# Second layer norm and routing-logit row pipeline: token-tile copies moved from GpSimd to VectorE, the kept-row copy left alone on GpSimd, and the square root shifted one step later on ScalarE

A Trainium2 kernel in raw Bass, reviewed for correctness before it was run.

## The reference

~~~python
import numpy as np
import jax
import jax.numpy as jnp
def _softmax(x, axis=-1):
    return jax.nn.softmax(x, axis=axis)
def _gelu(x):
    return jax.nn.gelu(x, approximate=True)
def _silu(x):
    return jax.nn.silu(x)
def _sigmoid(x):
    return jax.nn.sigmoid(x)
def _layernorm(x, axis=-1, eps=1e-05):
    m = jnp.mean(x, axis=axis, keepdims=True)
    v = jnp.var(x, axis=axis, keepdims=True)
    return (x - m) / jnp.sqrt(v + eps)
def _scatter_add(tgt, idx, src, axis=0):
    return tgt.at[idx].add(src)
def _segment_sum(src, seg, n):
    return jax.ops.segment_sum(src, seg, n)
kernel_name = 'mk_vit_tower_cls_d1_tok_img512_r4_51b2c3'
def setup_inputs(seed: int=0):
    np.random.seed(seed)
    _w = jnp.asarray
    def _rec_inputs():
        import jax
        import jax.numpy as jnp
        _rk = jax.random.key(seed)
        x = -0.000356955 + 1 * jax.random.normal(jax.random.fold_in(_rk, 1), (64, 3, 96, 96), jnp.float32)
        cls_tok = 0.02 * jax.random.normal(jax.random.fold_in(_rk, 5), (1, 1, 128), jnp.float32)
        return (x, cls_tok)
    x, cls_tok = _rec_inputs()
    def _L0_tok_setup():
        import jax, jax.numpy as jnp
        import numpy as np
        key = jax.random.key(seed)
        k1, k2, k3 = jax.random.split(key, 3)
        B, C, H, W = (128, 3, 224, 224)
        E, p = (128, 16)
        K = C * p * p
        img = jax.random.normal(k1, (B, C, H, W), dtype=jnp.float32)
        w = jax.random.normal(k2, (E, K), dtype=jnp.float32) * (1.0 / np.sqrt(K))
        b = jax.random.normal(k3, (E,), dtype=jnp.float32)
        return {'img': img, 'w': w, 'b': b, 'patch_size': p}
    _L0_tok_all = _L0_tok_setup()
    _L0_tok_in = {k: v for k, v in _L0_tok_all.items() if k in ('w', 'b')}
    del _L0_tok_all
    def _L0_attn_setup():
        import jax, jax.numpy as jnp
        import numpy as np
        import math
        B, L, DIM, H = (2, 512, 128, 8)
        key = jax.random.key(seed)
        ks = jax.random.split(key, 8)
        s = 0.02
        return {'x': jax.random.normal(ks[0], (B, L, DIM), dtype=jnp.float32), 'Wq': jax.random.normal(ks[1], (DIM, DIM), dtype=jnp.float32) * s, 'Wk': jax.random.normal(ks[2], (DIM, DIM), dtype=jnp.float32) * s, 'Wv': jax.random.normal(ks[3], (DIM, DIM), dtype=jnp.float32) * s, 'Wb': jax.random.normal(ks[4], (H, DIM), dtype=jnp.float32) * s, 'mixing': jax.random.normal(ks[5], (H, DIM), dtype=jnp.float32) * 0.2, 'Wd': jax.random.normal(ks[6], (DIM, DIM), dtype=jnp.float32) * s, 'bd': jax.random.normal(ks[7], (DIM,), dtype=jnp.float32) * s}
    _L0_attn_all = _L0_attn_setup()
    _L0_attn_in = {k: v for k, v in _L0_attn_all.items() if k in ('Wq', 'Wk', 'Wv', 'Wb', 'mixing', 'Wd', 'bd')}
    del _L0_attn_all
    def _L0_ffn_setup():
        import jax, jax.numpy as jnp
        import numpy as np
        D_MODEL, N_GROUPS, N_EXPERTS = (128, 8, 8)
        TOP_K_L1, TOP_K_L2 = (2, 2)
        BATCH, SEQ = (2, 128)
        key = jax.random.key(seed)
        ks = jax.random.split(key, 6)
        d, G, E = (D_MODEL, N_GROUPS, N_EXPERTS)
        scale = 0.02
        x = jax.random.normal(ks[0], (BATCH, SEQ, d), dtype=jnp.float32)
        g1 = jax.random.normal(ks[1], (d, G), dtype=jnp.float32) * scale
        g2 = jax.random.normal(ks[2], (G, d, E), dtype=jnp.float32) * scale
        W1 = jax.random.normal(ks[3], (G, E, d, 2 * d), dtype=jnp.float32) * scale
        b1 = jnp.zeros((G, E, 2 * d), dtype=jnp.float32)
        W2 = jax.random.normal(ks[4], (G, E, 2 * d, d), dtype=jnp.float32) * scale
        b2 = jnp.zeros((G, E, d), dtype=jnp.float32)
        return {'x': x, 'g1': g1, 'g2': g2, 'W1': W1, 'b1': b1, 'W2': W2, 'b2': b2}
    _L0_ffn_all = _L0_ffn_setup()
    _L0_ffn_in = {k: v for k, v in _L0_ffn_all.items() if k in ('g1', 'g2', 'W1', 'b1', 'W2', 'b2')}
    del _L0_ffn_all
    return {'x': x, 'cls_tok': cls_tok, 'L0_tok_w': _L0_tok_in['w'], 'L0_tok_b': _L0_tok_in['b'], 'L0_attn_Wq': _L0_attn_in['Wq'], 'L0_attn_Wk': _L0_attn_in['Wk'], 'L0_attn_Wv': _L0_attn_in['Wv'], 'L0_attn_Wb': _L0_attn_in['Wb'], 'L0_attn_mixing': _L0_attn_in['mixing'], 'L0_attn_Wd': _L0_attn_in['Wd'], 'L0_attn_bd': _L0_attn_in['bd'], 'L0_ffn_g1': _L0_ffn_in['g1'], 'L0_ffn_g2': _L0_ffn_in['g2'], 'L0_ffn_W1': _L0_ffn_in['W1'], 'L0_ffn_b1': _L0_ffn_in['b1'], 'L0_ffn_W2': _L0_ffn_in['W2'], 'L0_ffn_b2': _L0_ffn_in['b2']}
def reference(x, cls_tok, L0_tok_w, L0_tok_b, L0_attn_Wq, L0_attn_Wk, L0_attn_Wv, L0_attn_Wb, L0_attn_mixing, L0_attn_Wd, L0_attn_bd, L0_ffn_g1, L0_ffn_g2, L0_ffn_W1, L0_ffn_b1, L0_ffn_W2, L0_ffn_b2):
    import jax
    import jax.numpy as jnp
    def _L0_tok_ref(img, w, b, patch_size):
        import jax, jax.numpy as jnp
        import numpy as np
        B, C, H, W = img.shape
        p = patch_size
        Hp, Wp = (H // p, W // p)
        S = Hp * Wp
        patches = img.reshape(B, C, Hp, p, Wp, p)
        patches = patches.transpose(0, 2, 4, 1, 3, 5).reshape(B, S, C * p * p)
        out = jnp.einsum('bsk,ek->bse', patches, w) + b
        return out
    def _L0_attn_ref(x, Wq, Wk, Wv, Wb, mixing, Wd, bd):
        import jax, jax.numpy as jnp
        import numpy as np
        import math
        B, L, DIM, H = (2, 512, 128, 8)
        b, l, d = x.shape
        h = mixing.shape[0]
        dh = d // h
        q = x @ Wq.T
        k = x @ Wk.T
        v = (x @ Wv.T).reshape(b, l, h, dh).transpose(0, 2, 1, 3)
        scores = jnp.einsum('bld,hd,bsd->bhls', q, mixing, k)
        cb = jnp.einsum('bsd,hd->bhs', x, Wb)
        scale = math.sqrt(d / h)
        scores = (scores + cb[:, :, None, :]) / scale
        probs = jax.nn.softmax(scores, axis=-1)
        ctx = jnp.einsum('bhls,bhsd->bhld', probs, v)
        ctx = ctx.transpose(0, 2, 1, 3).reshape(b, l, d)
        return ctx @ Wd.T + bd
    def _L0_ffn_ref(x, g1, g2, W1, b1, W2, b2):
        import jax, jax.numpy as jnp
        import numpy as np
        D_MODEL, N_GROUPS, N_EXPERTS = (128, 8, 8)
        TOP_K_L1, TOP_K_L2 = (2, 2)
        BATCH, SEQ = (2, 128)
        B, S, d = x.shape
        G, E = (g1.shape[1], g2.shape[2])
        xt = x.reshape(-1, d)
        logits1 = xt @ g1
        v1, i1 = jax.lax.top_k(logits1, TOP_K_L1)
        w1 = jax.nn.softmax(v1.astype(jnp.float32), axis=-1).astype(x.dtype)
        c1 = jnp.sum(jax.nn.one_hot(i1, G, dtype=x.dtype) * w1[..., None], axis=1)
        logits2 = jnp.einsum('td,gde->tge', xt, g2)
        v2, i2 = jax.lax.top_k(logits2, TOP_K_L2)
        w2 = jax.nn.softmax(v2.astype(jnp.float32), axis=-1).astype(x.dtype)
        c2 = jnp.sum(jax.nn.one_hot(i2, E, dtype=x.dtype) * w2[..., None], axis=2)
        h = jax.nn.relu(jnp.einsum('td,gedh->tgeh', xt, W1) + b1)
        y = jnp.einsum('tgeh,gehd->tged', h, W2) + b2
        group_out = jnp.einsum('tged,tge->tgd', y, c2)
        out = jnp.einsum('tgd,tg->td', group_out, c1)
        return out.reshape(B, S, d)
    h = _L0_tok_ref(x, L0_tok_w, L0_tok_b, 16)
    h = jnp.concatenate([jnp.broadcast_to(cls_tok, (h.shape[0], 1, h.shape[2])), h], axis=1)
    h = h + _L0_attn_ref(_layernorm(h, axis=-1), L0_attn_Wq, L0_attn_Wk, L0_attn_Wv, L0_attn_Wb, L0_attn_mixing, L0_attn_Wd, L0_attn_bd)
    h = h + _L0_ffn_ref(_layernorm(h, axis=-1), L0_ffn_g1, L0_ffn_g2, L0_ffn_W1, L0_ffn_b1, L0_ffn_W2, L0_ffn_b2)
    return h
_drawn_inputs = setup_inputs
def setup_inputs(seed=0):
    import zlib
    import numpy as np
    out = dict(_drawn_inputs(seed))
    spreads = {'L0_ffn_b1': (0.0, 0.8), 'L0_ffn_b2': (0.0, 0.1)}
    factors = {'cls_tok': 8.0,
     'L0_attn_Wq': 8.0,
     'L0_attn_Wk': 8.0,
     'L0_attn_Wb': 34.749,
     'L0_attn_mixing': 8.0,
     'L0_attn_bd': 3.27,
     'L0_ffn_W1': 3.643,
     'L0_ffn_W2': 2.752}
    for name, (base, spread) in spreads.items():
        noise = np.random.default_rng([zlib.crc32(name.encode()), seed]).standard_normal(out[name].shape)
        drawn = base * np.exp(spread * noise) if base else spread * noise
        out[name] = jnp.asarray(drawn.astype(out[name].dtype))
    for name, factor in factors.items():
        out[name] = (out[name] * factor).astype(out[name].dtype)
    return out
~~~

## The kernel before

This version passed the check below.

Parts that the change does not touch are left out, as marked.

~~~python
from contextlib import ExitStack
import concourse.bass as bass
from concourse import mybir
P = 128
IMAGES = 64
PATCHES = 36
TOK = PATCHES + 1
D = 128
K_CHUNKS = 3 * 16 * 16 // P
HEADS = 8
DH = D // HEADS
T = IMAGES * TOK
TILES = -(-T // P)
TP = TILES * P
LAST = T - (TILES - 1) * P
GROUP = 8
GROUPS_OF_IMAGES = IMAGES // GROUP
GP = GROUP * PATCHES
GT = GROUP * TOK
PAIRS = IMAGES // 2
PT = 2 * TOK
HS = HEADS * TOK
NG = 8
NE = 8
EXPERTS = NG * NE
HID = 2 * D
PICKS = 4
EXPERT_TILES = T * PICKS // P + EXPERTS
SLOTS = EXPERT_TILES * P
RING = 6
SPLITS = 3
XN_STORES = 4
EPS = 1e-5
SCALE = (D / HEADS) ** -0.5
MID = T // 2
LOW = -3.0e38
C_TOKW = 0
C_Q = C_TOKW + K_CHUNKS * P
C_K = C_Q + D
C_V = C_K + D
C_D = C_V + D
C_R = C_D + D
C_B = C_R + NG + EXPERTS
C_MIX = C_B + HEADS
C_B1 = C_MIX + HEADS
C_TOKB = C_B1 + 2 * EXPERTS
C_CLS = C_TOKB + 1
C_BD = C_CLS + 1
C_ALL = C_BD + 1
ALU = mybir.AluOpType
ACT = mybir.ActivationFunctionType
AX = mybir.AxisListType
# ... lines 53 to 57 left out
def build(nc, patches, small, w1_dram, w2_dram, b2_dram, out):
    assert T * PICKS % P == 0 and EXPERT_TILES % RING == 0 and PAIRS % 2 == 0 and GROUPS_OF_IMAGES % 2 == 0
    with ExitStack() as ctx:
        def sb(name, shape, dt=F32):
            return ctx.enter_context(nc.sbuf_tensor(name, shape, dt))
        def sem(name):
            return ctx.enter_context(nc.semaphore(name))
        bank = [ctx.enter_context(nc.psum_tensor(f"bank{i}", [P, 512], F32)) for i in range(8)]
        bias_dram = nc.dram_tensor("bias_dram", [SPLITS, HEADS, T], BF16, kind="Internal").ap()
        xn_dram = nc.dram_tensor("xn_dram", [TP, D], F32, kind="Internal").ap()
        y_dram = nc.dram_tensor("y_dram", [SLOTS, D], F32, kind="Internal").ap()
# ... lines 69 to 186 left out
        S = {n: sem(n) for n in """
# ... lines 188 to 192 left out
            xs_copied qs_copied km_done score_mm v_mm v_done maxed lessened exped summed inverted probs_done
            probs_turned pT_done context_mm ctx_copied context_turned ctxT_done project_mm h_added pads_done
            hs_copied h_turned h_rowed stat_done moments_done sd_done rstd_done xn_rowed xn_kept xn_turned xnT_done logit_mm logit_done
            route gap_ready exp_ready mask_ready rank_mm c_ready share_ready step_c ecol_ready erow_mm tiles_known
            onehot_done table_mm table_done rank_read
# ... lines 198 to 204 left out
        out_stored = [S["out_stored_a"], S["out_stored_b"]]
        def steps(eng, n, lag, step, ahead=0):
            first = (lag + 3) // 2 * 2
            last = n - ahead - (n - ahead - first) % 2
            for i in range(first):
                step(i, i % 2, i, n)
            if last > first:
                with_loop(eng, first, last, 2, lambda i: (step(i, 0, None, n), step(i + 1, 1, None, n)))
            for i in range(last, n + lag):
                step(i, i % 2, i, n)
# ... lines 215 to 217 left out
        def live(known, lag, n):
            return known is None or 0 <= known - lag < n
        def past(known, m):
            return known is None or known >= m
        def ahead_by_lag(eng, lags):
            for name, lag in lags.items():
                eng.sem_inc(S[name], lag)
        def expert_steps(eng, deep, apart, step):
            for j in range(apart * RING):
                step(j, j, j % RING, j // RING)
            with eng.Fori(apart, EXPERT_TILES // RING, 1) as turn:
                for slot in range(RING):
                    step(turn * RING + slot, None, slot, turn)
            for j in range(EXPERT_TILES, EXPERT_TILES + deep):
                step(j, j, j % RING, j // RING)
# ... lines 233 to 239 left out
        def _(sp):
            sp.dma_start(wp[:, :], small).then_inc(S["small_loaded"], 16)
            for g in range(2):
                sp.dma_start(x_sb[:, g], patches[g]).then_inc(x_loaded[g], 16)
            with sp.Fori(1, GROUPS_OF_IMAGES // 2, 1) as turn:
                g = turn * 2
                for r in range(2):
                    sp.wait_ge(x_loaded[r], g * 8)
                    sp.dma_start(x_sb[:, ds(g + r, 1)], patches[ds(g + r, 1)].rearrange("g p c n -> p g c n")
                                 ).then_inc(x_loaded[r], 16)
            sp.dma_start(b2[:, :], b2_dram).then_inc(S["b2_loaded"], 16)
            sp.wait_ge(S["bias_split"], GROUPS_OF_IMAGES + 2)
            for s in range(SPLITS):
                sp.dma_start(bias_dram[s], bias_parts[:, s]).then_inc(S["bias_stored"], 16)
            sp.wait_ge(S["bias_stored"], 16 * SPLITS)
            pieces = PAIRS // 2
            piece = EXPERTS * HID // pieces
            def load_weights(k):
                sp.dma_start(w1[:, ds(k * piece, piece)], w1_dram[:, ds(k * piece, piece)]).then_inc(S["w1_loaded"], 16)
                sp.dma_start(w2[:, ds(k * piece, piece)], w2_dram[:, ds(k * piece, piece)]).then_inc(S["w2_loaded"], 16)
            for r in range(2):
                sp.dma_start(bias_row[:, r].rearrange("s (h t) -> s h t", h=HEADS),
                             bias_dram[:, :, r * PT:(r + 1) * PT]).then_inc(bias_loaded[r], 16)
            load_weights(0)
            with sp.Fori(1, PAIRS // 2, 1) as turn:
                p = turn * 2
                for r in range(2):
                    sp.wait_ge(S["score_mm"], p + r - 1)
                    sp.dma_start(bias_row[:, r].rearrange("s (h t) -> s h t", h=HEADS),
                                 bias_dram[:, :, ds((p + r) * PT, PT)]).then_inc(bias_loaded[r], 16)
                load_weights(turn)
            per_store = -(-TILES // XN_STORES)
            for k in range(XN_STORES):
                a, b = k * per_store, min(TILES, (k + 1) * per_store)
                sp.wait_ge(S["xn_kept"], b + 2)
                sp.dma_start(xn_dram[a * P:b * P].rearrange("(i p) d -> p i d", p=P), xn_row[:, a:b]
                             ).then_inc(S["xn_stored"], 16)
            with sp.Fori(0, EXPERT_TILES // RING, 1) as turn:
                j = turn * RING
                for r in range(RING):
                    sp.wait_ge(S["y_done"], j + r + 1 + 2)
                    sp.dma_start(y_dram[ds((j + r) * P, P)], y_sb[:, r]).then_inc(y_stored[r], 16)
            rows = out.rearrange("b s d -> (b s) d")
            with sp.Fori(0, (TILES - 1) // 2, 1) as turn:
                i = turn * 2
                for r in range(2):
                    sp.wait_ge(S["acc_done"], i + r + 1)
                    sp.dma_start(rows[ds((i + r) * P, P)], acc[:, r]).then_inc(out_stored[r], 16)
            sp.wait_ge(S["acc_done"], TILES)
            sp.dma_start(rows[(TILES - 1) * P:T], acc[0:LAST, 0]).then_inc(out_stored[0], 16)
            sp.wait_ge(out_stored[0], 16 * (TILES // 2 + 1))
            sp.wait_ge(out_stored[1], 16 * (TILES // 2))
        @block.gpsimd
        def _(pool):
            g = nc.gpsimd
            g.memset(ident[:, :], 0.0)
            g.memset(earlier[:, :], 1.0)
            g.memset(tok_val[:, :], 0.0)
            g.memset(average[:, :], 1.0 / D).then_inc(S["pool_step"], 1)
            pool.wait_ge(S["pool_step"], 1)
            g.affine_select(out=ident[:, :], in_=ident[:, :], compare_op=ALU.not_equal, fill=1.0, base=0,
                            pattern=[[-1, P]], channel_multiplier=1).then_inc(S["pool_step"], 1)
            g.affine_select(out=earlier[:, :], in_=earlier[:, :], compare_op=ALU.is_gt, fill=0.0, base=0,
                            pattern=[[1, P]], channel_multiplier=-1)
            pool.wait_ge(S["pool_step"], 2)
            g.tensor_scalar(center[:, :], ident[:, :], 1.0 / D, None, ALU.subtract)
            g.memset(ones_b[:, :], 1.0)
            g.memset(ones_f[:, :], 1.0)
            g.memset(ctx_sb[:, :], 0.0)
            g.memset(eps[:, :], EPS)
            g.iota(iota8[:, :], pattern=[[1, NE]], base=0, channel_multiplier=0, allow_small_or_imprecise_dtypes=True)
            g.iota(iota_slot[:, :], pattern=[[1, P]], base=0, channel_multiplier=0, allow_small_or_imprecise_dtypes=True)
# ... lines 312 to 314 left out
            g.iota(tok_val[:, 0:TILES - 1], pattern=[[P, TILES - 1]], base=-MID, channel_multiplier=1,
                   allow_small_or_imprecise_dtypes=True)
            g.iota(tok_val[0:LAST, TILES - 1:TILES], pattern=[[P, 1]], base=(TILES - 1) * P - MID, channel_multiplier=1,
                   allow_small_or_imprecise_dtypes=True).then_inc(S["consts_made"], 1)
            mix = wp[:, C_MIX:C_MIX + HEADS].unsqueeze(2).to_broadcast([P, HEADS, TOK])
            def mix_keys(p, r):
                for a in range(2):
                    last = g.tensor_tensor(
                        km[:, r, a].rearrange("p (h s) -> p h s", h=HEADS),
                        kT[:, ds(p * PT + a * TOK, TOK)].unsqueeze(1).to_broadcast([P, HEADS, TOK]), mix, ALU.mult)
                last.then_inc(S["km_done"], 1)
            pool.wait_ge(S["bias_split"], GROUPS_OF_IMAGES + 2)
            pool.wait_ge(S["k_done"], GROUPS_OF_IMAGES + 2)
            mix_keys(0, 0)
            def attend(p, r, known, n):
                if known is None or known + 1 < n:
                    if past(known, 1):
                        pool.wait_ge(S["score_mm"], p)
                    mix_keys(p + 1, 1 - r)
                pool.wait_ge(S["inverted"], p + 1)
                e = e_sb[:, r, :, 0:TOK]
                g.tensor_tensor(e, e, inv_total[:, r].unsqueeze(2).to_broadcast([P, HEADS, TOK]), ALU.mult
                                ).then_inc(S["probs_done"], 1)
            steps(pool, PAIRS, 0, attend, ahead=1)
            pool.wait_ge(S["h_added"], PAIRS + 3)
            ahead_by_lag(pool, {"xn_kept": 2})
            def rows(i, r, known, n):
                if live(known, 0, n):
                    if past(known, 2):
                        pool.wait_ge(S["h_turned"], i - 1)
                    g.tensor_copy(hs[:, r], hT[:, ds(i * P, P)]).then_inc(S["hs_copied"], 1)
                if live(known, 2, n):
                    pool.wait_ge(S["xn_rowed"], i)
                    g.tensor_copy(xn_row[:, ds(i - 2, 1)].rearrange("p i d -> p (i d)"), xn_now[:, r]
                                  ).then_inc(S["xn_kept"], 1)
            steps(pool, TILES, 2, rows)
            pool.wait_ge(S["share_ready"], 1)
            n_c = [0]
            def link(ins):
                n_c[0] += 1
                ins.then_inc(S["step_c"], 1)
                pool.wait_ge(S["step_c"], n_c[0])
            def bc(a, shape):
                return a.to_broadcast(shape)
            sh2 = [share[:, 1, b, :].rearrange("p (i a) -> p i a", a=2).unsqueeze(3) for b in range(2)]
            link(g.tensor_tensor(sel, oh2[0], bc(sh2[0], [P, TILES, 2, NE]), ALU.mult))
            link(g.tensor_tensor(tmp_x, oh2[1], bc(sh2[1], [P, TILES, 2, NE]), ALU.mult))
            link(g.tensor_tensor(sel, sel, tmp_x, ALU.add))
            for a in range(2):
                sh1 = share[:, 0, a, 0:TILES].unsqueeze(2)
                link(g.tensor_tensor(sel[:, :, a], sel[:, :, a], bc(sh1, [P, TILES, NE]), ALU.mult))
            call = c_all.rearrange("p i (g e) -> p i g e", g=NG)
            link(g.tensor_tensor(call, bc(oh1[0].unsqueeze(3), [P, TILES, NG, NE]),
                                 bc(sel[:, :, 0].unsqueeze(2), [P, TILES, NG, NE]), ALU.mult))
            pool.wait_ge(S["rank_read"], 1)
            link(g.tensor_tensor(prod, bc(oh1[1].unsqueeze(3), [P, TILES, NG, NE]),
                                 bc(sel[:, :, 1].unsqueeze(2), [P, TILES, NG, NE]), ALU.mult))
            g.tensor_tensor(call, call, prod, ALU.add).then_inc(S["c_ready"], 1)
            pool.wait_ge(S["xn_stored"], 16 * XN_STORES)
            def gather(j, r, again):
                copied = j + r + 1 if not again else pool.to_reg(j + r + 1)
                pool.wait_ge(S["table_done"], 1)
                pool.wait_ge(S["idx_copied"], copied)
                g.indirect_dma_start(xg[:, r], None, xn_dram, bass.IndirectOffsetOnAxis(idx_now[:, r:r + 1], 0)
                                     ).then_inc(gathered[r], 16)
            for r in range(RING):
                gather(0, r, False)
            with pool.Fori(1, EXPERT_TILES // RING, 1) as turn:
                j = turn * RING
                for r in range(RING):
                    gather(j, r, True)
            for r in range(RING):
                pool.wait_ge(y_stored[r], 16 * (EXPERT_TILES // RING))
            def fetch(i, r, again):
                copied = i + 1 if not again else pool.to_reg(i + 1)
                pool.wait_ge(S["table_done"], 1)
                pool.wait_ge(S["pos_copied"], copied)
                for k in range(PICKS):
                    g.indirect_dma_start(y_got[:, r, k], None, y_dram,
                                         bass.IndirectOffsetOnAxis(pos_now[:, r, k:k + 1], 0)).then_inc(y_fetched[r], 16)
            fetch(0, 0, False)
            fetch(1, 1, False)
            with pool.Fori(1, (TILES - 1) // 2, 1) as turn:
                i = turn * 2
                fetch(i, 0, True)
# ... lines 400 to 402 left out
        def _(act):
            s = nc.scalar
            act.wait_ge(S["small_loaded"], 16)
            act.wait_ge(S["consts_made"], 1)
            ahead_by_lag(act, {"spread_done": 1, "q_done": 2})
            def embed(i, r, known, n):
                if live(known, 0, n):
                    act.wait_ge(S["embed_mm"], i + 1)
                    s.activation(hT[:, ds(i * GT, GT)].rearrange("p (b t) -> p b t", t=TOK)[:, :, 1:TOK],
                                 bank[0][:, 0:GP].rearrange("p (b t) -> p b t", t=PATCHES), ACT.Identity,
                                 bias=wp[:, C_TOKB:C_TOKB + 1]).then_inc(S["h_placed"], 1)
                if live(known, 2, n):
                    act.wait_ge(S["qk_mm"], i + 1)
                    s.activation(qT[:, ds((i - 2) * GT, GT)], bank[4][:, 0:GT], ACT.Copy, scale=SCALE
                                 ).then_inc(S["q_done"], 1)
                if live(known, 1, n):
                    act.wait_ge(S["var_mm"], i + 1)
                    s.activation(spread, bank[3][:, 0:GT], ACT.Sqrt, bias=eps[:, :]).then_inc(S["spread_done"], 1)
                if live(known, 0, n):
                    act.wait_ge(S["center_mm"], i + 1)
                    s.activation(squares, bank[1 + r][:, 0:GT], ACT.Square).then_inc(S["squared"], 1)
            steps(act, GROUPS_OF_IMAGES, 2, embed)
            ahead_by_lag(act, {"v_done": 1, "pT_done": 1, "ctxT_done": 3})
            def attend(p, r, known, n):
                if live(known, 3, n):
                    act.wait_ge(S["context_turned"], p + 1)
                    s.activation(ctxT[:, :].rearrange("p (a t) -> p a t", a=2),
                                 bank[6][:, 0:P].rearrange("p (a t) -> p a t", a=2)[:, :, 0:TOK], ACT.Copy
                                 ).then_inc(S["ctxT_done"], 1)
                if live(known, 1, n):
                    act.wait_ge(S["v_mm"], p + 1)
                    s.activation(v_sb[:, 1 - r], bank[2][:, 0:2 * D].rearrange("p (a d) -> p a d", a=2), ACT.Copy
                                 ).then_inc(S["v_done"], 1)
                    act.wait_ge(S["probs_turned"], p + 1)
                    s.activation(pT[:, 1 - r],
                                 bank[3][:, :].rearrange("p (h a t) -> p h a t", h=4, a=2)[:, :, :, 0:TOK],
                                 ACT.Copy).then_inc(S["pT_done"], 1)
                if live(known, 0, n):
                    act.wait_ge(S["lessened"], p + 1)
                    s.activation(e_sb[:, r, :, 0:TOK], e_sb[:, r, :, 0:TOK], ACT.Exp).then_inc(S["exped"], 1)
            steps(act, PAIRS, 3, attend)
            act.wait_ge(S["h_added"], PAIRS + 3)
            ahead_by_lag(act, {"xnT_done": 2, "logit_done": 3})
            def rows(i, r, known, n):
                if live(known, 0, n):
                    act.wait_ge(S["h_turned"], i + 1)
                    s.activation(h_tok[:, ds(i, 1)].rearrange("p i d -> p (i d)"), bank[r][:, 0:P], ACT.Copy
                                 ).then_inc(S["h_rowed"], 1)
                if live(known, 2, n):
                    act.wait_ge(S["xn_turned"], i + 1)
                    s.activation(xnT2[:, r], bank[2 + r][:, 0:P], ACT.Copy).then_inc(S["xnT_done"], 1)
                if live(known, 0, n):
                    act.wait_ge(S["moments_done"], i + 1)
                    s.activation(sd2[:, r:r + 1], moments[:, r, 1:2], ACT.Sqrt, bias=eps[:, :]).then_inc(S["sd_done"], 1)
                if live(known, 3, n):
                    act.wait_ge(S["logit_mm"], i + 1)
                    s.activation(logits[:, ds(i - 3, 1)].rearrange("p i e -> p (i e)"),
                                 bank[5 - r][:, 0:NG + EXPERTS], ACT.Copy).then_inc(S["logit_done"], 1)
            steps(act, TILES, 3, rows)
            act.wait_ge(S["gap_ready"], 1)
            s.activation(egap, gap, ACT.Exp).then_inc(S["exp_ready"], 1)
            act.wait_ge(S["tiles_known"], 1)
            ahead_by_lag(act, {"relu_done": 1, "y_done": 2})
            def expert(j, known, slot, turn):
                n = EXPERT_TILES
                if live(known, 1, n):
                    e = expert_of(act, j - 1)
                    act.wait_ge(S["hidden_mm"], j + 1)
                    for half in range(2):
                        last = s.activation(hidT[:, (slot - 1) % 2, half],
                                            bank[2 + (slot - 1) % 2][:, half * P:half * P + P], ACT.Relu,
                                            bias=wp[:, ds(C_B1 + half * EXPERTS + e, 1)])
                    last.then_inc(S["relu_done"], 1)
                if live(known, 2, n):
                    back = (slot - 2) % RING
                    if past(known, RING + 2):
                        act.wait_ge(y_stored[back], 16 * (turn if slot >= 2 else turn - 1))
                    act.wait_ge(S["y_mm"], j + 1)
# ... lines 481 to 485 left out
            def biases(i, r, known, n):
                if live(known, 0, n):
                    if past(known, 2):
                        act.wait_ge(S["c_turned"], i - 1)
                    s.activation(c_now[:, r], c_all[:, ds(i, 1)].to_broadcast([P, 2, EXPERTS]), ACT.Copy
                                 ).then_inc(S["c_copied"], 1)
                    act.wait_ge(S["c_turned"], i + 1)
                    if past(known, 2):
                        act.wait_ge(S["b2_mm"], i - 1)
                    s.activation(cT[:, r], bank[r][0:EXPERTS, 0:P], ACT.Copy).then_inc(S["cT_done"], 1)
            steps(act, TILES, 0, biases)
        @block.tensor
        def _(pe):
            t = nc.tensor
            pe.wait_ge(S["small_loaded"], 16)
            pe.wait_ge(S["consts_made"], 1)
            ahead_by_lag(pe, {"var_mm": 1, "qk_mm": 2})
            pe.wait_ge(S["cls_placed"], 1)
            def embed(i, r, known, n):
# ... lines 505 to 521 left out
                if live(known, 0, n):
                    pe.wait_ge(S["h_placed"], i + 1)
                    t.matmul(bank[1 + r][:, 0:GT], center[:, :], hT[:, ds(i * GT, GT)], start=True, stop=True
                             ).then_inc(S["center_mm"], 1)
            steps(pe, GROUPS_OF_IMAGES, 2, embed)
            pe.wait_ge(S["q_done"], GROUPS_OF_IMAGES + 2)
            pe.wait_ge(S["k_done"], GROUPS_OF_IMAGES + 2)
            ahead_by_lag(pe, {"v_mm": 1, "probs_turned": 1, "context_mm": 2, "context_turned": 3, "project_mm": 3})
            def attend(p, r, known, n):
                if live(known, 0, n):
# ... lines 532 to 570 left out
            ahead_by_lag(pe, {"xn_turned": 2, "logit_mm": 3})
            def rows(i, r, known, n):
                if live(known, 0, n):
                    pe.wait_ge(S["hs_copied"], i + 1)
                    if past(known, 2):
                        pe.wait_ge(S["h_rowed"], i - 1)
                    t.transpose(bank[r][:, 0:P], hs[:, r], ident[:, :]).then_inc(S["h_turned"], 1)
                if live(known, 3, n):
                    pe.wait_ge(S["xnT_done"], i)
                    t.matmul(bank[5 - r][:, 0:NG + EXPERTS], xnT2[:, 1 - r], wp[:, C_R:C_R + NG + EXPERTS],
                             start=True, stop=True).then_inc(S["logit_mm"], 1)
                if live(known, 2, n):
                    pe.wait_ge(S["xn_rowed"], i)
                    t.transpose(bank[2 + r][:, 0:P], xn_now[:, r], ident[:, :]).then_inc(S["xn_turned"], 1)
            steps(pe, TILES, 3, rows)
            pe.wait_ge(S["mask_ready"], 1)
# ... lines 587 to 612 left out
            steps(pe, TILES, 0, table)
            pe.wait_ge(S["w1_loaded"], 16 * (PAIRS // 2))
            pe.wait_ge(S["w2_loaded"], 16 * (PAIRS // 2))
            pe.wait_ge(S["tiles_known"], 1)
            pe.wait_ge(S["table_done"], 1)
# ... lines 618 to 640 left out
            def biases(i, r, known, n):
                pe.wait_ge(S["c_copied"], i + 1)
                if past(known, 2):
                    pe.wait_ge(S["cT_done"], i - 1)
                t.transpose(bank[r][:, 0:P], c_now[:, r].rearrange("p a e -> p (a e)"), ident[:, :]).then_inc(S["c_turned"], 1)
                pe.wait_ge(S["cT_done"], i + 1)
                if past(known, 2):
                    pe.wait_ge(S["base_done"], i - 1)
                t.matmul(bank[2 + r][:, 0:D], cT[:, r], b2[:, :], start=True, stop=True).then_inc(S["b2_mm"], 1)
            steps(pe, TILES, 0, biases)
        @block.vector
        def _(dve):
            v = nc.vector
            dve.wait_ge(S["small_loaded"], 16)
            dve.wait_ge(S["consts_made"], 1)
            v.tensor_copy(hT[:, 0:T].rearrange("p (b t) -> p b t", t=TOK)[:, :, 0],
                          wp[:, C_CLS:C_CLS + 1].to_broadcast([P, IMAGES])).then_inc(S["cls_placed"], 1)
            v.memset(hT[:, T:TP], 0.0)
            v.memset(qT[:, T:TP], 0.0).then_inc(S["pads_done"], 1)
            ahead_by_lag(dve, {"inv_done": 1, "xn_done": 1, "k_done": 2, "bias_scaled": 2, "high_done": 2,
                               "high_left": 2, "middle_done": 2, "middle_left": 2, "bias_split": 2})
            def embed(i, r, known, n):
                if live(known, 2, n):
                    dve.wait_ge(S["qk_mm"], i + 1)
                    v.tensor_copy(kT[:, ds((i - 2) * GT, GT)], bank[5][:, 0:GT]).then_inc(S["k_done"], 1)
                    def part(n_):
                        return bias_parts[:, n_, ds((i - 2) * GT, GT)]
                    v.tensor_scalar(cb_f, bank[6][0:HEADS, 0:GT], SCALE, None, ALU.mult).then_inc(S["bias_scaled"], 1)
                    dve.wait_ge(S["bias_scaled"], i + 1)
                    v.tensor_copy(part(0), cb_f).then_inc(S["high_done"], 1)
# ... lines 671 to 678 left out
                if live(known, 1, n):
# ... lines 680 to 682 left out
                    v.tensor_tensor(xnT[:, ds((i - 1) * GT, GT)], bank[2 - r][:, 0:GT], inv, ALU.mult
                                    ).then_inc(S["xn_done"], 1)
            steps(dve, GROUPS_OF_IMAGES, 2, embed)
            dve.wait_ge(S["q_done"], GROUPS_OF_IMAGES + 2)
            dve.wait_ge(S["pads_done"], 1)
# ... lines 688 to 697 left out
            copies(0, 0)
            ahead_by_lag(dve, {"h_added": 3, "ctx_copied": 2})
            def attend(p, r, known, n):
                if live(known, 0, n):
                    if known is None or known + 1 < n:
                        copies(p + 1, 1 - r)
                    dve.wait_ge(S["score_mm"], p + 1)
# ... lines 705 to 709 left out
                                    ).then_inc(S["lessened"], 1)
                    for a in range(2):
                        last = v.tensor_copy(xs[:, r, a].rearrange("p (o t) -> p o t", o=2)[:, :, 0:TOK],
                                             xnT[:, ds(p * PT + a * TOK, TOK)].unsqueeze(1).to_broadcast([P, 2, TOK]))
                    last.then_inc(S["xs_copied"], 1)
                    dve.wait_ge(S["exped"], p + 1)
                    v.tensor_reduce(total[:, r], e_sb[:, r, :, 0:TOK], AX.X, ALU.add
                                    ).then_inc(S["summed"], 1)
                    dve.wait_ge(S["summed"], p + 1)
                    v.reciprocal(inv_total[:, r], total[:, r]).then_inc(S["inverted"], 1)
                if live(known, 3, n):
                    dve.wait_ge(S["project_mm"], p + 1)
                    hp = hT[:, ds((p - 3) * PT, PT)]
                    v.scalar_tensor_tensor(out=hp, in0=bank[7][:, 0:PT], scalar=wp[:, C_BD:C_BD + 1], in1=hp,
                                           op0=ALU.add, op1=ALU.add).then_inc(S["h_added"], 1)
                if live(known, 2, n):
                    dve.wait_ge(S["context_mm"], p + 1)
                    for o in range(2):
                        last = v.tensor_copy(
                            ctx_sb[:, :].rearrange("p (h o d) -> p h o d", o=2, d=DH)[:, :, o],
                            bank[4 + o][:, 0:D // 2].rearrange("p (h d) -> p h d", d=DH))
                    last.then_inc(S["ctx_copied"], 1)
            steps(dve, PAIRS, 3, attend, ahead=1)
            dve.wait_ge(S["h_added"], PAIRS + 3)
            ahead_by_lag(dve, {"rstd_done": 1, "xn_rowed": 1})
            def rows(i, r, known, n):
                if live(known, 0, n):
                    dve.wait_ge(S["h_rowed"], i + 1)
                    v.bn_stats(stats[:, r], h_tok[:, ds(i, 1)].rearrange("p i d -> p (i d)")).then_inc(S["stat_done"], 1)
                    dve.wait_ge(S["stat_done"], i + 1)
                if live(known, 1, n):
                    dve.wait_ge(S["sd_done"], i)
                    v.reciprocal(rstd2[:, 1 - r:2 - r], sd2[:, 1 - r:2 - r]).then_inc(S["rstd_done"], 1)
                if live(known, 0, n):
                    v.bn_aggr(moments[:, r], stats[:, r]).then_inc(S["moments_done"], 1)
                if live(known, 1, n):
                    dve.wait_ge(S["rstd_done"], i + 1)
                    if not live(known, 0, n):
                        dve.wait_ge(S["xn_kept"], i)
                        dve.wait_ge(S["xn_turned"], i)
                    v.tensor_scalar(xn_now[:, 1 - r], h_tok[:, ds(i - 1, 1)].rearrange("p i d -> p (i d)"),
                                    moments[:, 1 - r, 0:1], rstd2[:, 1 - r:2 - r], ALU.subtract, ALU.mult
                                    ).then_inc(S["xn_rowed"], 1)
            steps(dve, TILES, 1, rows)
            n_r = [0]
            def link(ins):
                n_r[0] += 1
                ins.then_inc(S["route"], 1)
                dve.wait_ge(S["route"], n_r[0])
            dve.wait_ge(S["logit_done"], TILES + 3)
            dve.wait_ge(S["xn_kept"], TILES + 2)
            def top2(x, n, best_a, best_b, hot_a, hot_b):
                def wide(a):
                    return a.unsqueeze(2).to_broadcast([P, n, NE])
                idx = tmp_i.rearrange("p i a e -> p (i a) e")[:, 0:n]
                rest = tmp_x.rearrange("p i a e -> p (i a) e")[:, 0:n]
                iota = iota8[:, :].unsqueeze(1).to_broadcast([P, n, NE])
                for m, hot in ((best_a, hot_a), (best_b, hot_b)):
                    link(v.tensor_reduce(m, x, AX.X, ALU.max))
                    link(v.tensor_tensor(idx, x, wide(m), ALU.is_equal))
                    link(v.scalar_tensor_tensor(out=idx, in0=idx, scalar=-float(NE), in1=iota, op0=ALU.mult, op1=ALU.add))
                    link(v.tensor_reduce(lowest[:, 0:n], idx, AX.X, ALU.min))
                    link(v.tensor_tensor(hot, idx, wide(lowest[:, 0:n]), ALU.is_equal))
                    if m is best_a:
                        link(v.scalar_tensor_tensor(out=rest, in0=hot, scalar=LOW, in1=x, op0=ALU.mult, op1=ALU.add))
                        x = rest
            def select(big, a, small_out):
                link(v.tensor_tensor(prod, big, oh1[a].unsqueeze(3).to_broadcast([P, TILES, NG, NE]), ALU.mult))
                link(v.tensor_reduce(small_out[:, :, a], prod.rearrange("p i g e -> p i e g"), AX.X, ALU.add))
            l1 = logits[:, :, 0:NG]
            l2 = logits[:, :, NG:NG + EXPERTS].rearrange("p i (g e) -> p i g e", g=NG)
            top2(l1, TILES, best[:, 0, 0, 0:TILES], best[:, 0, 1, 0:TILES], oh1[0], oh1[1])
            for a in range(2):
                select(l2, a, sel)
            flat = [x.rearrange("p i a e -> p (i a) e") for x in (sel, oh2[0], oh2[1])]
# ... lines 785 to 798 left out
            dve.wait_ge(S["exp_ready"], 1)
            link(v.tensor_scalar(den, egap, 1.0, None, ALU.add))
            link(v.reciprocal(share[:, :, 0], den))
            link(v.tensor_tensor(share[:, :, 1], egap, share[:, :, 0], ALU.mult))
# ... lines 803 to 811 left out
            totals = bank[TILES // per][:, (TILES % per) * EXPERTS:(TILES % per + 1) * EXPERTS]
            link(v.tensor_scalar(count_i, totals, float(P - 1), None, ALU.add))
            link(v.tensor_single_scalar(count_s, count_i, 7, ALU.arith_shift_right))
            link(v.tensor_copy(tiles_f, count_s))
            link(v.tensor_tensor_scan(tiles_end, ones_f[:, :], tiles_f, 0.0, ALU.mult, ALU.add))
            for c in range(2):
                link(v.tensor_scalar(cmp, tiles_end, tile_no[:, c:c + 1], None, ALU.is_le))
                ins = v.tensor_reduce(e_col[:, c:c + 1], cmp, AX.X, ALU.add)
                if c == 0:
# ... lines 821 to 823 left out
            link(v.tensor_tensor(base_e, tiles_end, tiles_f, ALU.subtract))
            link(v.tensor_scalar(base_e, base_e, float(P), None, ALU.mult))
            for k in range(-(-TILES // per)):
                n = min(per, TILES - k * per)
# ... lines 828 to 842 left out
            for b in range(2):
                link(v.tensor_tensor(tmp_x, tmp_i, oh2[b], ALU.mult))
                link(v.tensor_reduce(pos4[:, :, :, b], tmp_x, AX.X, ALU.add))
            link(v.tensor_scalar(pos_f, pos_f, float(SLOTS - 1), None, ALU.min))
            link(v.tensor_copy(pos_i, pos_f))
            link(v.tensor_single_scalar(hi_i, pos_i, 7, ALU.arith_shift_right))
            link(v.tensor_copy(hi_f, hi_i))
            link(v.scalar_tensor_tensor(out=lo_f, in0=hi_f, scalar=-float(P), in1=pos_f, op0=ALU.mult, op1=ALU.add))
            dve.wait_ge(S["erow_mm"], 1)
            v.tensor_scalar(tile_expert, bank[3][0:1, 0:2 * P], float(EXPERTS - 1), None, ALU.min
                            ).then_inc(S["tiles_known"], 1)
            def one_hots(i, r, known, n):
                if past(known, 2):
                    dve.wait_ge(S["table_mm"], i - 1)
                for k in range(PICKS):
                    v.tensor_scalar(onehot_slot[:, r, k], iota_slot[:, :], lo_f[:, ds(i, 1), k], None, ALU.is_equal)
                    last = v.tensor_scalar(onehot_tile[:, r, k], iota_tile[:, :], hi_f[:, ds(i, 1), k],
                                           tok_val[:, ds(i, 1)], ALU.is_equal, ALU.mult)
# ... lines 861 to 917 left out
def kernel(x, cls_tok, L0_tok_w, L0_tok_b, L0_attn_Wq, L0_attn_Wk, L0_attn_Wv, L0_attn_Wb, L0_attn_mixing, L0_attn_Wd,
# ... lines 919 to 938 left out
    aps = [nc.dram_tensor(k, v.shape, mybir.dt.from_np(v.dtype), kind="ExternalInput").ap() for k, v in arrays.items()]
    out = nc.dram_tensor("out", [IMAGES, TOK, D], F32, kind="ExternalOutput").ap()
# ... lines 941 to 944 left out
~~~

## The change

The row phase transposes each 128-token tile of `hT`, normalises it, transposes it back and forms the routing logits. The change takes the `hs` staging copy off GpSimd and gives it to VectorE, two tiles ahead of the transpose, so that the slower engine no longer stands at the head of the chain. GpSimd keeps only the copy of `xn_now` into `xn_row`, counted without a lag. ScalarE takes the square root for tile i-1 at the start of step i, so that it does not stall on the statistics of the tile it has just evacuated.

~~~diff
--- before.py
+++ after.py
@@ -270,9 +270,9 @@
                 load_weights(turn)
             per_store = -(-TILES // XN_STORES)
             for k in range(XN_STORES):
                 a, b = k * per_store, min(TILES, (k + 1) * per_store)
-                sp.wait_ge(S["xn_kept"], b + 2)
+                sp.wait_ge(S["xn_kept"], b)
                 sp.dma_start(xn_dram[a * P:b * P].rearrange("(i p) d -> p i d", p=P), xn_row[:, a:b]
                              ).then_inc(S["xn_stored"], 16)
             with sp.Fori(0, EXPERT_TILES // RING, 1) as turn:
                 j = turn * RING
@@ -335,20 +335,12 @@
                 e = e_sb[:, r, :, 0:TOK]
                 g.tensor_tensor(e, e, inv_total[:, r].unsqueeze(2).to_broadcast([P, HEADS, TOK]), ALU.mult
                                 ).then_inc(S["probs_done"], 1)
             steps(pool, PAIRS, 0, attend, ahead=1)
-            pool.wait_ge(S["h_added"], PAIRS + 3)
-            ahead_by_lag(pool, {"xn_kept": 2})
-            def rows(i, r, known, n):
-                if live(known, 0, n):
-                    if past(known, 2):
-                        pool.wait_ge(S["h_turned"], i - 1)
-                    g.tensor_copy(hs[:, r], hT[:, ds(i * P, P)]).then_inc(S["hs_copied"], 1)
-                if live(known, 2, n):
-                    pool.wait_ge(S["xn_rowed"], i)
-                    g.tensor_copy(xn_row[:, ds(i - 2, 1)].rearrange("p i d -> p (i d)"), xn_now[:, r]
-                                  ).then_inc(S["xn_kept"], 1)
-            steps(pool, TILES, 2, rows)
+            def keep(i, r, known, n):
+                pool.wait_ge(S["xn_rowed"], i + 2)
+                g.tensor_copy(xn_row[:, ds(i, 1)].rearrange("p i d -> p (i d)"), xn_now[:, r]).then_inc(S["xn_kept"], 1)
+            steps(pool, TILES, 0, keep)
             pool.wait_ge(S["share_ready"], 1)
             n_c = [0]
             def link(ins):
                 n_c[0] += 1
@@ -441,20 +433,21 @@
                     act.wait_ge(S["lessened"], p + 1)
                     s.activation(e_sb[:, r, :, 0:TOK], e_sb[:, r, :, 0:TOK], ACT.Exp).then_inc(S["exped"], 1)
             steps(act, PAIRS, 3, attend)
             act.wait_ge(S["h_added"], PAIRS + 3)
-            ahead_by_lag(act, {"xnT_done": 2, "logit_done": 3})
+            ahead_by_lag(act, {"sd_done": 1, "xnT_done": 2, "logit_done": 3})
             def rows(i, r, known, n):
+                if live(known, 1, n):
+                    act.wait_ge(S["moments_done"], i)
+                    s.activation(sd2[:, 1 - r:2 - r], moments[:, 1 - r, 1:2], ACT.Sqrt, bias=eps[:, :]
+                                 ).then_inc(S["sd_done"], 1)
                 if live(known, 0, n):
                     act.wait_ge(S["h_turned"], i + 1)
                     s.activation(h_tok[:, ds(i, 1)].rearrange("p i d -> p (i d)"), bank[r][:, 0:P], ACT.Copy
                                  ).then_inc(S["h_rowed"], 1)
                 if live(known, 2, n):
                     act.wait_ge(S["xn_turned"], i + 1)
                     s.activation(xnT2[:, r], bank[2 + r][:, 0:P], ACT.Copy).then_inc(S["xnT_done"], 1)
-                if live(known, 0, n):
-                    act.wait_ge(S["moments_done"], i + 1)
-                    s.activation(sd2[:, r:r + 1], moments[:, r, 1:2], ACT.Sqrt, bias=eps[:, :]).then_inc(S["sd_done"], 1)
                 if live(known, 3, n):
                     act.wait_ge(S["logit_mm"], i + 1)
                     s.activation(logits[:, ds(i - 3, 1)].rearrange("p i e -> p (i e)"),
                                  bank[5 - r][:, 0:NG + EXPERTS], ACT.Copy).then_inc(S["logit_done"], 1)
@@ -730,8 +723,12 @@
                             bank[4 + o][:, 0:D // 2].rearrange("p (h d) -> p h d", d=DH))
                     last.then_inc(S["ctx_copied"], 1)
             steps(dve, PAIRS, 3, attend, ahead=1)
             dve.wait_ge(S["h_added"], PAIRS + 3)
+            def copy_h(i, r):
+                v.tensor_copy(hs[:, r], hT[:, ds(i * P, P)]).then_inc(S["hs_copied"], 1)
+            copy_h(0, 0)
+            copy_h(1, 1)
             ahead_by_lag(dve, {"rstd_done": 1, "xn_rowed": 1})
             def rows(i, r, known, n):
                 if live(known, 0, n):
                     dve.wait_ge(S["h_rowed"], i + 1)
@@ -739,26 +736,29 @@
                     dve.wait_ge(S["stat_done"], i + 1)
                 if live(known, 1, n):
                     dve.wait_ge(S["sd_done"], i)
                     v.reciprocal(rstd2[:, 1 - r:2 - r], sd2[:, 1 - r:2 - r]).then_inc(S["rstd_done"], 1)
+                if known is None or known + 2 < n:
+                    copy_h(i + 2, r)
                 if live(known, 0, n):
                     v.bn_aggr(moments[:, r], stats[:, r]).then_inc(S["moments_done"], 1)
                 if live(known, 1, n):
                     dve.wait_ge(S["rstd_done"], i + 1)
+                    if past(known, 3):
+                        dve.wait_ge(S["xn_kept"], i - 2)
                     if not live(known, 0, n):
-                        dve.wait_ge(S["xn_kept"], i)
                         dve.wait_ge(S["xn_turned"], i)
                     v.tensor_scalar(xn_now[:, 1 - r], h_tok[:, ds(i - 1, 1)].rearrange("p i d -> p (i d)"),
                                     moments[:, 1 - r, 0:1], rstd2[:, 1 - r:2 - r], ALU.subtract, ALU.mult
                                     ).then_inc(S["xn_rowed"], 1)
-            steps(dve, TILES, 1, rows)
+            steps(dve, TILES, 1, rows, ahead=2)
             n_r = [0]
             def link(ins):
                 n_r[0] += 1
                 ins.then_inc(S["route"], 1)
                 dve.wait_ge(S["route"], n_r[0])
             dve.wait_ge(S["logit_done"], TILES + 3)
-            dve.wait_ge(S["xn_kept"], TILES + 2)
+            dve.wait_ge(S["xn_kept"], TILES)
             def top2(x, n, best_a, best_b, hot_a, hot_b):
                 def wide(a):
                     return a.unsqueeze(2).to_broadcast([P, n, NE])
                 idx = tmp_i.rearrange("p i a e -> p (i a) e")[:, 0:n]
~~~

## The check

The check is the build for the chip, then a run in the instruction-level simulator with its race detector on. The run must end, and the outputs must be finite and agree with the reference within bounds. The ways it can end:

A. it passes
B. a data race: two accesses to the same memory (SBUF, PSUM or DRAM) that nothing orders, a PSUM bank conflict among them
C. a semaphore race: a wait that different increments can meet, or an increment or clear that is not ordered with a wait and can change what the wait sees
D. deadlock or hang: instructions wait on each other for ever, whether the build finds the cycle, the simulator stops, or the run times out
E. NaN or inf turns up in an output or on the way
F. wrong values: finite, but they differ from the reference by more than the check allows
G. a read of memory that was never written or still holds another tile's data, or an access out of bounds
H. the build refuses the kernel: no space, an operand or instruction that the hardware rules do not allow, or a check of the builder such as low-precision accumulation
I. the chip stops the program with an error

## The review, before the run

Sizes: T = 2368, TILES = 19, LAST = 64. The VectorE call `steps(dve, TILES, 1, rows, ahead=2)` has first = 4 and last = 16. It loops over i = 4..15 and unrolls 16..19. ScalarE runs i = 0..21.

**`hs`.**
- VectorE copies tiles 0 and 1 up front. `copy_h(i + 2, r)` then runs for i = 0..16, giving 19 increments against PE's `hs_copied >= i + 1`.
- Slot reuse is ordered. `rows(i)` first waits for `h_rowed >= i + 1`; ScalarE signals that after `h_turned >= i + 1`, so the transpose of tile i has finished reading the slot.
- The source `hT` is covered by VectorE's wait on `h_added` and by the earlier pad wait. Safe.

**`xn_kept`.**
- There is no lag now, so tile k gives k+1. SP waits for 5, 10, 15, 19, and routing waits for TILES = 19. All match.
- Tile i-1 overwrites the slot of tile i-3, and `xn_kept >= i - 2` is that tile's count. The guard `past(known, 3)` starts at the first reuse. Safe.

**`xn_rowed`.** It is seeded with 1, so tile k gives k+2. `keep` waits for `i + 2`, and PE waits for i on tile i-2. Safe. GpSimd no longer waits on `h_added`, but `xn_rowed` comes after it on VectorE.

**`xn_now` against PE.** In live steps `h_rowed(i)` follows PE's h transpose i, which follows PE's xn transpose of tile i-3 in program order. At i = 19 the explicit `xn_turned >= 19` is tile 16's count. Safe.

**`moments`.** Tile i overwrites tile i-2. ScalarE read that in step i-1, before `h_rowed(i)`. Safe.

**Deadlock.** ScalarE step i needs `moments_done >= i`, which VectorE posts in step i-1 before needing anything from ScalarE step i. PE step i needs a copy made in VectorE step i-2. No cycle.

**`sd_done` and `sd2`: the place that deserves the least trust.** ScalarE now executes `ahead_by_lag(act, {"sd_done": 1, ...})`. With that seed, the square root of tile k leaves `sd_done` = k+2. Before the change it left k+1.

VectorE still says `dve.wait_ge(S["sd_done"], i)` before taking the reciprocal of tile i-1, whose count is now i+1. The wait is one short, and is already met by tile i-2.

For i = 1..18 another wait hides this. VectorE has waited for `h_rowed >= i + 1`. In ScalarE step i the square root of tile i-1 is issued before that `h_rowed` copy, so in-order completion covers it.

At i = 19, `live(known, 0, n)` is false, so there is no `h_rowed` wait:
- r = 1, so VectorE reads `sd2[:, 0:1]` for tile 18.
- Its wait is `sd_done >= 19`, met by tile 17's square root in ScalarE step 18.
- ScalarE writes `sd2[:, 0:1]` for tile 18 in step 19, which raises `sd_done` to 20.
- That write waits for `moments_done >= 19`, posted by VectorE in step 18, before the reciprocal. This does not order write and read either way.
- The `xn_kept` and `xn_turned` waits come after the reciprocal and concern tiles 16 and earlier.

The ScalarE write and the VectorE read are therefore unordered. ScalarE must first finish step 18's `xnT2` and logit copies, so VectorE probably gets there first and reads tile 16's deviation. The value is finite but wrong for the last 64 tokens. A happens-before detector reports the conflict before any comparison of outputs. The wait needed is `i + 1`.

**Build.** Shapes and engines are ordinary; no new PSUM use; no uninitialised read, since slot 0 holds tile 16's value.

Chances: A 6%, B 83%, C 2%, D 2%, E 1%, F 4%, G 1%, H 1%, I 0%.

Forecast: B

## The result

The version failed with a data race.

~~~text
RaceCondition: Single-core race (core 0)
READ(arena) without proper synchronization with prior op WRITE(arena) which is Activation instruction #231, but this READ is only synchronized with Activation instructions through #228.
Prior Instruction I-869 : ACT Activation wait:S[moments_done]>=19 out=[dt.float32@arena_set+5642:[[14400, 128], [1, 1]]] in=[dt.float32@arena_set+5639:[[14400, 128], [1, 1]], dt.float32@eps_set:[[1, 128], [1, 1]], 1, 0] func=ActivationFunctionType.Sqrt  update:S[sd_done]++1
Current Instruction I-3040 : DVE Reciprocal wait:S[sd_done]>=19 out=[dt.float32@arena_set+5644:[[14400, 128], [1, 1]]] in=[dt.float32@arena_set+5642:[[14400, 128], [1, 1]]]  update:S[rstd_done]++1
~~~

## The repair

A later version passed the same check. Against the failing version:

~~~diff
--- before.py
+++ after.py
@@ -729,19 +729,19 @@
             copy_h(0, 0)
             copy_h(1, 1)
             ahead_by_lag(dve, {"rstd_done": 1, "xn_rowed": 1})
             def rows(i, r, known, n):
                 if live(known, 0, n):
                     dve.wait_ge(S["h_rowed"], i + 1)
                     v.bn_stats(stats[:, r], h_tok[:, ds(i, 1)].rearrange("p i d -> p (i d)")).then_inc(S["stat_done"], 1)
                     dve.wait_ge(S["stat_done"], i + 1)
                 if live(known, 1, n):
-                    dve.wait_ge(S["sd_done"], i)
+                    dve.wait_ge(S["sd_done"], i + 1)
                     v.reciprocal(rstd2[:, 1 - r:2 - r], sd2[:, 1 - r:2 - r]).then_inc(S["rstd_done"], 1)
                 if known is None or known + 2 < n:
                     copy_h(i + 2, r)
                 if live(known, 0, n):
                     v.bn_aggr(moments[:, r], stats[:, r]).then_inc(S["moments_done"], 1)
                 if live(known, 1, n):
                     dve.wait_ge(S["rstd_done"], i + 1)
                     if past(known, 3):
                         dve.wait_ge(S["xn_kept"], i - 2)
~~~

## Why

The fault is a wait that was not raised along with the counter it watches. The change makes ScalarE run `ahead_by_lag(act, {"sd_done": 1, "xnT_done": 2, "logit_done": 3})`, so the square root of tile k now leaves `sd_done` at k+2; before, it left k+1. VectorE still takes the reciprocal of tile i-1 behind `dve.wait_ge(S["sd_done"], i)`. The count that means tile i-1 is now i+1. The count i is already reached by tile i-2.

On steps 1 to 18 another wait covers the gap. VectorE first waits for `h_rowed >= i + 1`. In ScalarE's step i, the square root of tile i-1 stands before the copy that raises `h_rowed`, so that wait also implies the square root.

Step 19 is different. TILES is 19, so `live(known, 0, n)` is false and the `h_rowed` wait is skipped. Here r = 1, and VectorE reads `sd2[:, 0:1]` for tile 18 behind `sd_done >= 19`. That is the reader's wait in the message. The writer is ScalarE's step 19, whose wait `moments_done >= 19` is also printed. It raises `sd_done` to 20. The tile-17 square root of step 18 had already raised it to 19.

The tool's numbers agree. Taking one number per activation, and the write as #231, ScalarE's preceding step 18 counts back as follows:
- the logit copy is #230;
- the `xnT2` copy is #229;
- the `h_tok` copy is #228;
- the square root of tile 17 is #227.

VectorE's strongest knowledge is the `h_rowed >= 19` wait of its own step 18, which is #228. That is exactly the number in the message. The `sd_done >= 19` wait proves only #227 and adds nothing.

The other waits of step 19 do not help. `rstd_done`, `xn_kept` and `xn_turned` come after the reciprocal. `moments_done` orders an earlier VectorE instruction before the write, not the write before the read.

The repair changes one line, to `dve.wait_ge(S["sd_done"], i + 1)`. At i = 19 it asks for 20, which only the square root of tile 18 can supply. This is a cure: it makes the consumer wait for its own producer, and does not merely change what the detector sees. It adds no cycle: the square root that opens ScalarE's step i itself waits only for `moments_done >= i`, posted in VectorE's step i-1, and the ScalarE work before it needs nothing from VectorE's step i. On steps 1 to 18 it asks for nothing that `h_rowed` did not already imply.

Removing `"sd_done": 1` from the seed and keeping the wait at i should be equivalent in the lines printed (not run).

The moved `hs` copies, the unseeded `xn_kept` counts and the `ahead=2` loop bounds are unchanged by the repair, and the repaired version passed with them in place.

The evidence does not settle whether the failing run would have given wrong outputs. The message names the write as the prior operation, so it does not show a stale read.

## On a chip

Yes, depending on timing: nothing would hold the reciprocal until tile 18's square root has landed, so VectorE could use tile 16's deviation and normalise the last 64 tokens wrongly, with finite values and no error. This rests on the code's counts and on the Trainium skill's architecture overview, which says that engines run in parallel and order themselves only through semaphores; no chip run is shown.

## The review in hindsight

The review named the fault, the step, the two instructions and the repaired wait value. The deciding step was to recompute the meaning of `sd_done` under the new seed, "the square root of tile k leaves `sd_done` = k+2", and compare it with the unchanged wait. It then asked which other wait hides the shortfall, and found the one step where that wait is skipped, i = 19. Stopping at steps 1 to 18 would have made the short wait look harmless.

One sentence was a guess: "VectorE probably gets there first and reads tile 16's deviation". It considered the copies ScalarE must finish, but did not weigh VectorE's own remaining work in step 18: the wait on `rstd_done`, the wait on `xn_kept` and the tile-17 `tensor_scalar`. The tool lists the write as the prior operation, so the report does not support that order. The forecast did not depend on it, since the review had already shown that nothing orders the pair.

## What to carry to other kernels

When a change adds or removes a starting credit on a semaphore, rewrite every wait on that semaphore from "the count after tile k", and check each against the tile it consumes. A wait that is one short can be covered by another wait through most of a pipeline, so go through the drain steps, where the guards on live work may drop that other wait. Judge the pair by whether a wait orders it, not by which engine seems likely to be later.
